# A change to a kernel

A Trainium2 kernel in raw Bass. Each change is traced through the code before it is run; then its result is given, and at the end why.

## The inputs

From the reference program:

~~~python
kernel_name = 'mk_adj_resnorm_d4_adj_r2_b1f5b5'
~~~

The reference program's inputs, by name, type and shape:

~~~text
x: float32 [128, 128, 128]
adj: float32 [128, 128, 128]
nodemask: float32 [128, 128]
L0_gnn_W: float32 [128, 128]
L0_gnn_bias: float32 [128]
L0_gnn_prelu_a: float32 []
L1_gnn_weight: float32 [128, 128]
L1_gnn_bias: float32 [128]
L2_gnn_weight: float32 [5, 128, 128]
L2_gnn_w_ih: float32 [384, 128]
L2_gnn_w_hh: float32 [384, 128]
L2_gnn_b_ih: float32 [384]
L2_gnn_b_hh: float32 [384]
L3_gnn_W1: float32 [5, 128, 256]
L3_gnn_b1: float32 [5, 256]
L3_gnn_W2: float32 [5, 256, 128]
L3_gnn_b2: float32 [5, 128]
L3_gnn_fusion_w: float32 [5]
~~~

## The kernel

This version passes the check below. Parts that the changes do not touch are left out, as marked.

~~~python
from contextlib import ExitStack
import concourse.bass as bass
from concourse import mybir
ALU = mybir.AluOpType
ACT = mybir.ActivationFunctionType
F32 = mybir.dt.float32
F32R = mybir.dt.float32r
F16 = mybir.dt.float16
AX_X = mybir.AxisListType.X
P = 128
EPS = 1e-5
RUNS = [[(0, 25)], [(0, 9)], [(0, 1), (9, 6)], [(6, 3), (12, 3)], [(3, 3), (9, 3)]]
SIZES = [sum(n for _, n in runs) for runs in RUNS]
OFFS = [sum(SIZES[:g]) for g in range(len(SIZES))]
SLOTS = sum(SIZES)
NODES = SIZES[0]
# ... lines 17 to 19 left out
def graph_stack_kernel(nc, x, adj, nodemask, w0, bias0, prelu_a, w1, bias1, gw, w_ih, w_hh,
                       b_ih, b_hh, l3_w1, l3_b1, l3_w2, l3_b2, fusion_w, out):
    B, N, D = x.shape
    L = gw.shape[0]
    G4 = 4
    STEPS_A = B // G4
    ITERS = B // (2 * G4)
    GC = 16
    STEPS_C = B // GC
# ... lines 29 to 34 stand in the diff
    GATE = 3 * D
    HC = l3_w1.shape[2] // P
    CS = GC * SLOTS
    SMALL = 6 + NG + NG * HC
    assert N == P and D == P
    an_dram = nc.dram_tensor("an_dram", (B, sum(SQ)), F32, kind="Internal").ap()
    adj_nm = adj.rearrange("s n m -> n s m")
    x_nm = x.rearrange("s n d -> n s d")
    out_nm = out.rearrange("s n d -> n s d")
    ctx = ExitStack()
    with ctx:
        def sem(name):
            return ctx.enter_context(nc.semaphore(name))
        def sb(name, shape, dt=F32, scope=ctx):
            return scope.enter_context(nc.sbuf_tensor(name, shape, dt))
        x2 = sb("x2", [P, B * D])
# ... lines 51 to 55 left out
        bih, bhh = smallT[:, 0:3], smallT[:, 3:6]
        b2T, b1T = smallT[:, 6:6 + NG], smallT[:, 6 + NG:SMALL]
        nbn = sb("nbn", [P, 1])
        brz = sb("brz", [P, 2])
        maskT = sb("maskT", [P, B])
        half = sb("half", [P, GC])
        eps = sb("eps", [P, GC])
        minus = sb("minus", [P, GC])
        wx_hi = sb("wx_hi", [P, L * GATE], F32R)
        wx_lo = sb("wx_lo", [P, L * GATE], F32R)
        wh_hi = sb("wh_hi", [P, GATE], F32R)
        wh_lo = sb("wh_lo", [P, GATE], F32R)
# ... lines 68 to 73 left out
        bank = [psum[:, i * 512:(i + 1) * 512] for i in range(8)]
# ... lines 75 to 82 left out
        adj25 = sb("adj25", [P, NODES * NODES], scope=sa)
        cmp_a = sb("cmp_a", [P, sum(SQ)], scope=sa)
        deg = sb("deg", [P, SLOTS], scope=sa)
# ... lines 86 to 111 left out
        m2 = sb("m2", [P, B // 2 * 2 * SLOTS])
        n2 = sb("n2", [P, B // 2 * 2 * SLOTS])
        X2S = [sb(f"x2s{s}", [P, G4 * D]) for s in range(2)]
# ... lines 115 to 117 left out
        YB = [sb(f"yb{s}", [P, G4 * D]) for s in range(2)]
        STB = [sb(f"stb{s}", [P, G4 * 6]) for s in range(2)]
        MVB = [sb(f"mvb{s}", [P, G4 * 2]) for s in range(2)]
        VEB = [sb(f"veb{s}", [P, G4]) for s in range(2)]
        RSB = [sb(f"rsb{s}", [P, G4]) for s in range(2)]
        sbb = ExitStack()
        A16 = [sb(f"a16_{s}", [P, G4 * N], F16, scope=sbb) for s in range(2)]
        HT = [sb(f"ht{s}", [P, G4 * N], scope=sbb) for s in range(2)]
        HT_HI = [sb(f"hth{s}", [P, G4 * N], F32R, scope=sbb) for s in range(2)]
        HT_LO = [sb(f"htl{s}", [P, G4 * N], F32R, scope=sbb) for s in range(2)]
        PT_HI = [sb(f"pth{s}", [P, G4 * N], F32R, scope=sbb) for s in range(2)]
        PT_LO = [sb(f"ptl{s}", [P, G4 * N], F32R, scope=sbb) for s in range(2)]
        HN_HI = [sb(f"hnh{s}", [P, G4 * D], F16, scope=sbb) for s in range(2)]
        HN_LO = [sb(f"hnl{s}", [P, G4 * D], F16, scope=sbb) for s in range(2)]
        RT = [sb(f"rt{s}", [P, G4 * N], scope=sbb) for s in range(2)]
        ZW = [sb(f"zw{s}", [P, G4 * N], scope=sbb) for s in range(2)]
        ZH = [sb(f"zh{s}", [P, G4 * N], scope=sbb) for s in range(2)]
# ... lines 135 to 141 left out
        YO = sb("yo", [P, 2 * GC * D])
# ... lines 143 to 171 left out
        n2_zero = sem("n2_zero")
# ... lines 173 to 186 left out
        b_ldx, b_lda, b_a16 = sem2("b_ldx"), sem2("b_lda"), sem2("b_a16")
        b_t0, b_h0 = sem2("b_t0"), sem2("b_h0")
        b_hnh, b_hnl, b_hth, b_htl = sem2("b_hnh"), sem2("b_hnl"), sem2("b_hth"), sem2("b_htl")
        b_at, b_ph, b_pl = sem2("b_at"), sem2("b_ph"), sem2("b_pl")
        b_R, b_I, b_Z = sem2("b_R"), sem2("b_I"), sem2("b_Z")
        b_r, b_t1, b_t2, b_z, b_n = sem2("b_r"), sem2("b_t1"), sem2("b_t2"), sem2("b_z"), sem2("b_n")
        b_zh, b_hn, b_q, b_h, b_tp = sem2("b_zh"), sem2("b_hn"), sem2("b_q"), sem2("b_h"), sem2("b_tp")
        b_ye, b_ym = sem2("b_ye"), sem2("b_ym")
        b_y, b_bs, b_mv, b_ve, b_rs, b_x3 = (sem2("b_y"), sem2("b_bs"), sem2("b_mv"), sem2("b_ve"),
                                             sem2("b_rs"), sem2("b_x3"))
# ... lines 197 to 209 left out
        c_out = [sem(f"c_out{i}") for i in range(2)]
# ... lines 211 to 218 left out
        def run_a(eng, role):
# ... lines 220 to 222 left out
            with eng.Fori(2, STEPS_A // 4) as j:
# ... lines 224 to 228 left out
        def run_b(eng, half_step):
            n = len(items)
            def item(i, it):
                at = it + i // n
                if isinstance(at, int) and not 0 <= at < ITERS:
# ... lines 234 to 240 stand in the diff
                    half(j, it)
            half(-1, 0)
            body(0)
# ... lines 244 to 250 stand in the diff
                step(k, lambda lag: 0 <= k - lag < STEPS_C)
        def wait_apart(eng, signal, value):
            eng.wait_ge(w_ident, 2)
            eng.wait_ge(signal, value)
        def slots(t, g):
            return t.rearrange("p (s c) -> p s c", c=SLOTS)[:, :, OFFS[g]:OFFS[g] + SIZES[g]]
        def slots2(lo, g):
            two = psum[:, lo * 512:(lo + 2) * 512].rearrange("p (b x) -> p b x", b=2)[:, :, 0:GC // 2 * SLOTS]
            return two.rearrange("p b (s c) -> p b s c", c=SLOTS)[:, :, :, OFFS[g]:OFFS[g] + SIZES[g]]
        def by_group(lo, g):
            second = 0 < g < NG - 1
            c = GC * (OFFS[g] - NODES) if second else GC * NODES if g else 0
            return bank[lo + second][:, c:c + GC * SIZES[g]]
        def grp(t, g):
            return t[:, GC * OFFS[g]:GC * (OFFS[g] + SIZES[g])]
        def per_graph(ap, g):
            return ap.rearrange("p (s n) -> p s n", n=SIZES[g])
        def cols(t, i):
            return t[:, i * P:(i + 1) * P]
# ... lines 270 to 272 left out
        def _(sp):
# ... lines 274 to 290 left out
            def load_a(k, m, has):
                if not has(0):
                    return
                if not (isinstance(k, int) and k < 4):
                    sp.wait_ge(a_xu, k - 3)
                sp.dma_start(v4(ADJ[m][:, :]), adj_nm[:, bass.ds(k * G4, G4), :]).then_inc(a_ld[m], 16)
                sp.dma_start(v4(X0[m][:, :]), x_nm[:, bass.ds(k * G4, G4), :]).then_inc(a_ld[m], 16)
            for k in range(4):
                load_a(k, k, lambda lag: True)
            sp.dma_start(adj25[:, :].rearrange("s (i j) -> s i j", i=NODES),
                         adj[:, 0:NODES, 0:NODES]).then_inc(w_ld_a25, 16)
# ... lines 302 to 306 left out
            with sp.Fori(1, STEPS_A // 4) as j:
                for m in range(4):
                    load_a(j * 4 + m, m, lambda lag: True)
            def load_b(s, it):
                if not (isinstance(it, int) and it == 0):
                    sp.wait_ge(b_t0[s], it)
                    sp.wait_ge(b_hnl[s], L * it - (L - 1))
                    sp.wait_ge(b_a16[s], it)
                q = it * 2 + s
                sp.dma_start(X2S[s][:, :], x2[:, bass.ds(q * G4 * D, G4 * D)]).then_inc(b_ldx[s], 16)
                sp.dma_start(v4(ADJR[s][:, :]), adj_nm[:, bass.ds(q * G4, G4), :]).then_inc(b_lda[s], 16)
            sp.wait_ge(w_v, W_AN)
            sp.dma_start(an_dram, anT[:, :]).then_inc(an_st, 16)
# ... lines 320 to 326 stand in the diff
            an = [an_dram[:, SQ_OFFS[g]:SQ_OFFS[g] + SQ[g]].rearrange("s (j i) -> j s i", i=SIZES[g])
                  for g in range(NG)]
            for g in range(NG):
                at = 0
                for m0, cnt in RUNS[g]:
                    for par in range(G4):
                        r, c = par * NODES + m0, par * SLOTS + OFFS[g]
                        sp.dma_start(m2v[r:r + cnt, :, c:c + SIZES[g]], an[g][at:at + cnt, par:B:G4, :])\
                          .then_inc(l3_ld, 16)
                    at += cnt
                for par in range(2):
# ... lines 338 to 344 stand in the diff
                for s in range(2):
                    sp.wait_ge(b_x3[s], (k + 1) * G4 * GC // (2 * G4))
                xv = x2[0:NODES, k * GC * D:(k + 1) * GC * D].rearrange("p (q t d) -> p q t d", t=G4, d=D)
                for t in range(G4):
                    sp.dma_start(X3Q[k % 4][t * NODES:(t + 1) * NODES, :].rearrange("p (q d) -> p q d", d=D),
                                 xv[:, :, t, :]).then_inc(c_ldx[k % 4], 16)
            for s in range(2):
                sp.wait_ge(b_t0[s], ITERS)
                sp.wait_ge(b_hnl[s], L * (ITERS - 1) + 1)
                load_c(s)
            for s in range(2):
                sp.wait_ge(b_a16[s], ITERS)
                load_c(2 + s)
            for k in range(STEPS_C + 2):
                if 4 <= k + 2 < STEPS_C:
                    sp.wait_ge(c_xq, k - 1)
                    load_c(k + 2)
                if k >= 2:
                    sp.wait_ge(c_yq, k - 1)
                    for t in range(G4):
                        sp.dma_start(out_nm[0:NODES, (k - 2) * GC + t:(k - 1) * GC:G4, :],
                                     XQ[k % 2][t * NODES:(t + 1) * NODES, :].rearrange("p (q d) -> p q d", d=D))\
                          .then_inc(c_outq[k % 2], 16)
                if 1 <= k <= STEPS_C:
# ... lines 369 to 379 stand in the diff
            nc.gpsimd.memset(ident[:, :], 0.0).then_inc(w_ident, 1)
            pool.wait_ge(w_ident, 1)
            nc.gpsimd.affine_select(out=ident[:, :], in_=ident[:, :], compare_op=ALU.not_equal, fill=1.0,
                                    base=0, pattern=[[-1, P]], channel_multiplier=1).then_inc(w_ident, 1)
            nc.gpsimd.memset(half[:, :], -0.5).then_inc(w_consts, 1)
# ... lines 385 to 393 left out
            def rstd(mv, ve, rs, n, s_mv, at, s_ve, s_rs):
                pool.wait_ge(s_mv, at)
                nc.gpsimd.tensor_tensor(ve[:, :], mv.rearrange("p (s t) -> p s t", t=2)[:, :, 1],
                                        eps[:, 0:n], ALU.add).then_inc(s_ve, 1)
                pool.wait_ge(s_ve, at)
                nc.gpsimd.tensor_tensor(rs, ve[:, :], half[:, 0:n], ALU.pow).then_inc(s_rs, 1)
            def step_a(k, m, has):
                p = m % 2
                if has(1):
# ... lines 403 to 405 left out
                    nc.gpsimd.tensor_tensor(WS0[(m - 1) % 2][:, :], UP[:, :], X0[(m - 1) % 4][:, :], ALU.add)\
                      .then_inc(a_xu, 1)
                if has(2):
                    rstd(MV0[p][:, :], VE0, RS0[p][:, :], G4, a_mv0, k - 1, a_ve0, a_rs0)
                if has(4):
                    rstd(MV1[p][:, :], VE1, RS1[p][:, :], G4, a_mv1, k - 3, a_ve1, a_rs1)
                    nc.gpsimd.tensor_tensor(NM1[p][:, :], MV1[p][:, 0:2 * G4:2], minus[:, 0:G4], ALU.mult)\
                      .then_inc(a_nmn, 1)
                    pool.wait_ge(a_rs1, k - 3)
                    pool.wait_ge(a_nmn, k - 3)
                    nc.gpsimd.tensor_tensor(NM1[p][:, :], NM1[p][:, :], RS1[p][:, :], ALU.mult)\
# ... lines 417 to 427 stand in the diff
                    pool.wait_ge(b_hth[s], n1)
                    if l == 0:
                        pool.wait_ge(b_h0[s], it + 1)
                    nc.gpsimd.tensor_tensor(HT_LO[s][:, :], HT[s][:, :], HT_HI[s][:, :].bitcast(F32),
                                            ALU.subtract).then_inc(b_htl[s], 1)
                if prev:
                    s, l, it = prev
                    n1 = it * L + l + 1
# ... lines 436 to 460 stand in the diff
                    nc.gpsimd.tensor_tensor(yo, x3, MVC[:, 2 * c0:2 * c1:2].unsqueeze(2).to_broadcast([P, ON_POOL, D]),
                                            ALU.subtract).then_inc(c_dev, 1)
                    pool.wait_ge(c_dev, k)
                    nc.gpsimd.tensor_tensor(yo, yo, RSC[:, c0:c1].unsqueeze(2).to_broadcast([P, ON_POOL, D]),
                                            ALU.mult).then_inc(c_yop, 1)
                if has(2):
                    pool.wait_ge(c_mvq, k - 1)
                    nc.gpsimd.tensor_tensor(VEQ[0:QN, :], MVQ[0:QN, 1:2 * QUADS:2], eps[0:QN, 0:QUADS], ALU.add)\
# ... lines 469 to 472 left out
                if has(0):
# ... lines 474 to 477 left out
                    rstd(MVC[:, h * GC * 2:(h + 1) * GC * 2], VEC, RSC[:, h * GC:(h + 1) * GC], GC,
# ... lines 479 to 481 left out
        def _(act):
            act.wait_ge(w_tr, 1)
            nc.scalar.activation(maskT[:, :], bank[5][:, 0:P], ACT.Copy).then_inc(w_ev, 1)
            nc.scalar.activation(wT[:, 0:3 * P], bank[6][:, 0:3 * P], ACT.Copy).then_inc(w_ev, 1)
            nc.scalar.activation(wT[:, 3 * P:7 * P], bank[4][:, :], ACT.Copy).then_inc(w_ev, 1)
            nc.scalar.activation(wT[:, 7 * P:8 * P], bank[5][:, P:2 * P], ACT.Copy).then_inc(w_ev, 1)
            nc.scalar.activation(smallT[:, :], bank[5][:, 2 * P:2 * P + SMALL], ACT.Copy).then_inc(w_ev, 1)
            nc.scalar.activation(wh_hi[:, :], bank[7][:, 0:3 * P], ACT.Copy).then_inc(w_hi, 1)
            for l in range(L):
                act.wait_ge(w_prod, l + 1)
                nc.scalar.activation(wx_hi[:, l * GATE:(l + 1) * GATE], bank[l][:, 0:GATE], ACT.Copy)\
                  .then_inc(w_hi, 1)
            act.wait_ge(w_v, W_FMX)
            nc.scalar.activation(fw[:, :], fw[:, :], ACT.Exp, bias=fmx[:, 0:1], accum_out=fsum[:, 0:1])\
              .then_inc(w_exp, 1)
            def step_a(k, m, has):
# ... lines 498 to 502 left out
                if has(0):
# ... lines 504 to 506 left out
                    nc.scalar.activation(ADJT[m][:, :], bank[0][:, :], ACT.Copy).then_inc(a_adjT, 1)
                if has(3):
                    act.wait_ge(a_y1, k - 2)
                    nc.scalar.activation(YT1[:, :], bank[3][:, :], ACT.Copy).then_inc(a_yT1, 1)
                if has(1):
                    if has(2):
                        act.wait_ge(a_w0, k - 1)
                    nc.scalar.activation(UN[:, :], bank[2][:, :], ACT.Relu, scale=-1.0).then_inc(a_un, 1)
                if has(0):
                    act.wait_ge(a_y0, k + 1)
                    nc.scalar.activation(YT0[:, :], bank[1][:, :], ACT.Copy).then_inc(a_yT0, 1)
                if has(5):
                    wait_apart(act, a_nm1, k - 4)
                    p = (m - 5) % 2
                    for i in range(G4):
                        last = nc.scalar.activation(x2[:, bass.ds(((k - 5) * G4 + i) * D, D)],
                                                    cols(WS1[p], i), ACT.Identity,
                                                    bias=NM1[p][:, i:i + 1], scale=RS1[p][:, i:i + 1])
# ... lines 525 to 549 stand in the diff
                    nc.scalar.activation(RT[s][:, :], bank[4 * s][:, :], ACT.Sigmoid,
                                         bias=brz[:, 0:1]).then_inc(b_r[s], 1)
# ... lines 552 to 573 stand in the diff
            def apply_c(k, some):
                h = k % 2
                for i in some:
                    c = h * GC + i
                    last = nc.scalar.activation(YO[:, c * D:(c + 1) * D],
                                                x2[:, (k * GC + i) * D:(k * GC + i + 1) * D],
                                                ACT.Identity, bias=NMC[:, c:c + 1], scale=RSC[:, c:c + 1])
                last.then_inc(c_yoh, 1)
            def step_c(k, has):
# ... lines 583 to 589 stand in the diff
                    nc.scalar.activation(SP_T[:, :].rearrange("p (b x) -> p b x", b=2),
                                         psum[:, 2 * 512:4 * 512].rearrange("p (b x) -> p b x", b=2)[:, :, 0:CS // 2],
                                         ACT.Copy).then_inc(c_st, 1)
                if has(1):
                    act.wait_ge(c_n, k)
                    nc.scalar.activation(TN[0:2 * SLOTS, :], psum[0:2 * SLOTS, 6 * 512:8 * 512], ACT.Copy)\
                      .then_inc(c_tn, 1)
                if has(0):
                    act.wait_ge(c_h[0], k + 1)
                    for g in range(NG):
                        last = nc.scalar.activation(grp(HID[0], g), by_group(0, g), ACT.Relu,
                                                    bias=b1T[:, g * HC:g * HC + 1])
                    last.then_inc(c_rh[0], 1)
                if has(1):
                    act.wait_ge(c_o, k)
                    ov = OT[:, :].rearrange("p (b s c) -> p b s c", b=2, c=NODES)
                    oa = OA[:, :].rearrange("p (b s c) -> p b s c", b=2, c=ADDED)
                    for g in range(NG):
                        c = OFFS[g] - NODES
                        nc.scalar.activation(oa[:, :, :, c:c + SIZES[g]] if g else ov, slots2(2, g), ACT.Relu,
                                             bias=nwb2[:, g:g + 1], scale=nw[:, g:g + 1]).then_inc(c_ro, 1)
                    apply_c(k - 1, range(ON_ACT // 2, ON_ACT))
                if has(0):
                    act.wait_ge(c_t, k + 1)
                    for g in TT_ON_ACT:
                        last = nc.scalar.activation(slots(TT[:, :], g), per_graph(by_group(4, g), g), ACT.Copy)
                    last.then_inc(c_tt, 1)
            for s in range(2):
                act.wait_ge(b_tp[s], ITERS * L)
            run_c(step_c)
        @block.vector
        def _(dve):
            def norm(tile, st, mv, n, s_in, at, s_bs, s_mv):
                wait_apart(dve, s_in, at)
                for i in range(n):
                    last = nc.vector.bn_stats(st[:, 6 * i:6 * i + 6], tile[:, i * D:(i + 1) * D])
                last.then_inc(s_bs, 1)
                wait_apart(dve, s_bs, at)
                for i in range(n):
                    last = nc.vector.bn_aggr(mv[:, 2 * i:2 * i + 2], st[:, 6 * i:6 * i + 6])
                last.then_inc(s_mv, 1)
            def apply(dst, tile, mv, rs, n, s_rs, at, s_out):
                dve.wait_ge(s_rs, at)
                for i in range(n):
                    last = nc.vector.tensor_scalar(dst(i), tile[:, i * D:(i + 1) * D], mv[:, 2 * i:2 * i + 1],
                                                   rs[:, i:i + 1], ALU.subtract, ALU.mult)
                last.then_inc(s_out, 1)
            dve.wait_ge(w_hi, 1)
            nc.vector.tensor_tensor(wh_lo[:, :], bank[7][:, 0:3 * P], wh_hi[:, :].bitcast(F32),
                                    ALU.subtract).then_inc(w_lo, 1)
            for l in range(L):
                dve.wait_ge(w_hi, l + 2)
                sl = slice(l * GATE, (l + 1) * GATE)
                nc.vector.tensor_tensor(wx_lo[:, sl], bank[l][:, 0:GATE], wx_hi[:, sl].bitcast(F32),
                                        ALU.subtract).then_inc(w_lo, 1)
            dve.wait_ge(w_ld_bias, 16 * 5)
            dve.wait_ge(w_zero, 3)
            nc.vector.tensor_scalar(nalpha[:, :], alpha[:, :], -1.0, None, ALU.mult).then_inc(w_bias, 1)
# ... lines 648 to 652 left out
            for i in range(2):
                nc.vector.tensor_tensor(v4(bias_kn[i][32:33, :]),
                                        bias_in[i][32:33, :].unsqueeze(1).to_broadcast([1, G4, D]),
                                        bias_hi[i][32:33, :].bitcast(F32).unsqueeze(1).to_broadcast([1, G4, D]),
                                        ALU.subtract).then_inc(w_bias, 1)
# ... lines 658 to 684 left out
            for g in range(NG):
                last = nc.vector.tensor_reduce(deg[:, OFFS[g]:OFFS[g] + SIZES[g]], ca[g], AX_X, ALU.add)
            link(last)
            link(nc.vector.tensor_scalar(deg0[:, :], deg[:, :], 0.0, None, ALU.is_equal))
            link(nc.vector.tensor_tensor(deg[:, :], deg[:, :], deg0[:, :], ALU.add))
            link(nc.vector.tensor_scalar(deg0[:, :], deg0[:, :], -1.0, 1.0, ALU.mult, ALU.add))
            dve.wait_ge(w_pow, 1)
            link(nc.vector.tensor_tensor(dinv[:, :], dinv[:, :], deg0[:, :], ALU.mult))
            an = [anT[:, SQ_OFFS[g]:SQ_OFFS[g] + SQ[g]].rearrange("s (j i) -> s j i", i=SIZES[g])
                  for g in range(NG)]
            for g in range(NG):
                d = dinv[:, OFFS[g]:OFFS[g] + SIZES[g]]
                last = nc.vector.tensor_tensor(an[g], ca[g].rearrange("s i j -> s j i"),
                                               d.unsqueeze(1).to_broadcast([P, SIZES[g], SIZES[g]]), ALU.mult)
            link(last)
            for g in range(NG):
                d = dinv[:, OFFS[g]:OFFS[g] + SIZES[g]]
                last = nc.vector.tensor_tensor(an[g], an[g],
                                               d.unsqueeze(2).to_broadcast([P, SIZES[g], SIZES[g]]), ALU.mult)
# ... lines 704 to 706 left out
            link(nc.vector.tensor_scalar(nw[:, :], fw[:, :], fsum[:, 0:1], None, ALU.mult))
            link(nc.vector.tensor_tensor(nwb2[:, :], nw[:, :], b2T[:, :], ALU.mult))
            assert count[0] == W_ALL
            def step_a(k, m, has):
                if has(1):
                    dve.wait_ge(a_un, k)
                    dve.wait_ge(a_xu, k)
                    nc.vector.scalar_tensor_tensor(WS0[(m - 1) % 2][:, :], UN[:, :], nalpha[:, 0:1],
                                                   WS0[(m - 1) % 2][:, :], ALU.mult, ALU.add).then_inc(a_w0, 1)
                if has(2):
                    p = m % 2
                    apply(lambda i: cols(X1[(m - 2) % 4], i), WS0[p], MV0[p], RS0[p], G4, a_rs0, k - 1, a_x1)
                if has(3):
# ... lines 720 to 723 left out
                    nc.vector.tensor_tensor(WS1[p][:, :], bank[4][:, :], X1[(m - 3) % 4][:, :], ALU.add)\
                      .then_inc(a_w1, 1)
                if has(1):
                    p = (m - 1) % 2
                    norm(WS0[p], ST0, MV0[p], G4, a_w0, k, a_bs0, a_mv0)
                if has(3):
# ... lines 730 to 738 stand in the diff
                    nc.vector.tensor_scalar(A16[s][:, :], ADJR[s][:, :], 0.0, None, ALU.not_equal)\
                      .then_inc(b_a16[s], 1)
# ... lines 741 to 769 stand in the diff
                    dve.wait_ge(b_ph[s], n1)
                    nc.vector.tensor_tensor(PT_LO[s][:, :], bank[4 * s + 3][:, :],
                                            PT_HI[s][:, :].bitcast(F32), ALU.subtract).then_inc(b_pl[s], 1)
# ... lines 773 to 799 stand in the diff
                    h = (k + 1) % 2
                    wait_apart(dve, c_rs, k)
                    nc.vector.scalar_tensor_tensor(NMC[:, h * GC:(h + 1) * GC],
                                                   MVC[:, h * GC * 2:(h + 1) * GC * 2:2], -1.0,
                                                   RSC[:, h * GC:(h + 1) * GC], ALU.mult, ALU.mult)\
                      .then_inc(c_nm, 1)
                if has(2):
# ... lines 807 to 810 left out
                    nc.vector.tensor_tensor(xq[0:QN, :], bank[0][0:QN, :], X3Q[(k - 2) % 4][0:QN, :], ALU.add)\
                      .then_inc(c_xq, 1)
                    wait_apart(dve, c_xq, k - 1)
                    for i in range(QUADS):
                        last = nc.vector.bn_stats(STQ[0:QN, 6 * i:6 * i + 6], xq[0:QN, i * D:(i + 1) * D])
                    last.then_inc(c_bsq, 1)
                    wait_apart(dve, c_bsq, k - 1)
                    for i in range(QUADS):
                        last = nc.vector.bn_aggr(MVQ[0:QN, 2 * i:2 * i + 2], STQ[0:QN, 6 * i:6 * i + 6])
                    last.then_inc(c_mvq, 1)
                if has(0):
                    for s in range(2):
                        dve.wait_ge(b_x3[s], (k + 1) * G4 * GC // (2 * G4))
                    for i in range(GC):
                        last = nc.vector.bn_stats(STC[:, 6 * i:6 * i + 6], x2[:, (k * GC + i) * D:(k * GC + i + 1) * D])
# ... lines 826 to 830 left out
                    for i in range(GC):
                        c = k % 2 * GC + i
                        last = nc.vector.bn_aggr(MVC[:, 2 * c:2 * c + 2], STC[:, 6 * i:6 * i + 6])
                    last.then_inc(c_mv, 1)
                if has(2):
                    xq = XQ[k % 2]
                    wait_apart(dve, c_rsq, k - 1)
                    for i in range(QUADS):
                        last = nc.vector.tensor_scalar(xq[0:QN, i * D:(i + 1) * D], xq[0:QN, i * D:(i + 1) * D],
                                                       MVQ[0:QN, 2 * i:2 * i + 1], RSQ[0:QN, i:i + 1],
                                                       ALU.subtract, ALU.mult)
                    last.then_inc(c_yq, 1)
                if has(0):
                    dve.wait_ge(c_h[1], k + 1)
                    for g in range(NG):
                        last = nc.vector.tensor_scalar(grp(HID[1], g), by_group(6, g),
                                                       b1T[:, g * HC + 1:g * HC + 2], 0.0, ALU.add, ALU.max)
                    last.then_inc(c_rh[1], 1)
                if has(1):
# ... lines 850 to 852 left out
                    for done, (n0, cnt, at) in enumerate(ADDS):
                        if done == ADDS_FREE:
                            dve.wait_ge(c_add, (k - 1) * len(ADDS) + done)
                        nc.vector.tensor_tensor(ov[:, :, n0:n0 + cnt], ov[:, :, n0:n0 + cnt],
                                                oa[:, :, at:at + cnt], ALU.add).then_inc(c_add, 1)
# ... lines 858 to 864 left out
        def _(pe):
# ... lines 866 to 890 left out
            def step_a(k, m, has):
# ... lines 892 to 903 left out
                if has(3):
                    mp = (m - 3) % 4
                    pe.wait_ge(a_x1, k - 2)
                    four(bank[3], lambda i: cols(X1[mp], i), lambda i: cols(ADJT[mp], i), a_y1)
                if has(0):
                    pe.wait_ge(a_adjT, k + 1)
                    four(bank[1], lambda i: cols(X0[m], i), lambda i: cols(ADJT[m], i), a_y0)
                if has(3):
# ... lines 912 to 914 left out
                    four(bank[4], lambda i: cols(YT1, i), lambda i: w1_sb[:, :], a_z1, bias_kn[1])
            run_a(pe, step_a)
            W2 = 2 * SLOTS
            def support(k):
                pe.wait_ge(c_ldx[k % 4], 16 * G4 * (k // 4 + 1))
                w4 = G4 * SLOTS
                for q in range(QUADS):
                    c = q % 2 * w4
                    last = mm(bank[2 + q // 2][:, c:c + w4], X3Q[k % 4][0:QN, q * D:(q + 1) * D],
                              m2[0:QN, (k * QUADS + q) * w4:(k * QUADS + q + 1) * w4], start=True, stop=True)
                last.then_inc(c_s, 1)
            def hi_passes(dst, w_h, w_l, col, h, start):
                mm(dst[:, :], w_h[:, col:col + P], h[:, :], start=start, stop=False)
                mm(dst[:, :], w_l[:, col:col + P], h[:, :], start=False, stop=False)
            def lo_pass(dst, w_h, col, lo, stop):
                return mm(dst[:, :], w_h[:, col:col + P], lo[:, :], start=False, stop=stop)
            def start(s, it):
                pe.wait_ge(b_ldx[s], 16 * it + 16)
                if not (isinstance(it, int) and it == 0):
                    pe.wait_ge(b_h[s], it * L)
                for i in range(G4):
                    last = nc.tensor.transpose(cols(bank[4 * s + 2], i), cols(X2S[s], i), ident[:, :])
                last.then_inc(b_t0[s], 1)
            def half_b(cur, prev, nxt, tails):
                if cur:
                    s, l, it = cur
                    n0 = it * L + l
                    n1 = n0 + 1
                    first = isinstance(n0, int) and n0 == 0
                    g = l * GATE
                    b_r0, b_z1, b_n2, b_m3 = bank[4 * s:4 * s + 4]
                    pe.wait_ge(b_hth[s], n1)
                    if not first:
                        pe.wait_ge(b_z[s], n0)
                    hi_passes(b_z1, wh_hi, wh_lo, P, HT_HI[s], True)
                    if l == 0:
                        pe.wait_ge(b_a16[s], it + 1)
                    if not first:
                        pe.wait_ge(b_t2[s], n0)
                    pe.wait_ge(b_hnh[s], n1)
# ... lines 955 to 980 stand in the diff
                    s, l, it = prev
                    if not cur:
                        pe.wait_ge(l3_ld, 16 * L3_LOADS)
                        pe.wait_ge(b_h[0], ITERS * L)
                        pe.wait_ge(b_t2[0], ITERS * L)
                        support(0)
                    pe.wait_ge(b_h[s], it * L + l + 1)
                    for i in range(G4):
                        last = nc.tensor.transpose(cols(bank[4 * s], i), cols(HT[s], i), ident[:, :])
# ... lines 990 to 997 stand in the diff
            def step_c(k, has):
                if has(2):
                    pe.wait_ge(c_add, (k - 1) * len(ADDS))
                    for q in range(QUADS):
# ... lines 1002 to 1015 left out
                def hid(c, lo):
                    for g in range(NG):
                        last = mm(by_group(lo, g), v1[:, (g * HC + c) * P:(g * HC + c + 1) * P],
                                  slots(SP_T[:, :], g), start=True, stop=True)
                    last.then_inc(c_h[c], 1)
                if has(0):
                    pe.wait_ge(c_st, k + 1)
                    if k == 0:
                        pe.wait_ge(b_ye[0], ITERS)
                        pe.wait_ge(b_z[0], ITERS * L)
# ... lines 1026 to 1028 left out
                if has(1):
                    pe.wait_ge(c_tn, k)
                    for i in range(PAIRS):
                        c = i % (PAIRS // 2) * W2
                        last = mm(bank[2 + i // (PAIRS // 2)][:, c:c + W2], TN[0:W2, i * P:(i + 1) * P],
                                  n2[0:W2, ((k - 1) * PAIRS + i) * W2:((k - 1) * PAIRS + i + 1) * W2],
                                  start=True, stop=True)
                    last.then_inc(c_o, 1)
                if has(0):
                    if k == 0:
                        pe.wait_ge(b_h[1], ITERS * L)
                        pe.wait_ge(b_t2[1], ITERS * L)
                    hid(1, 6)
                    if k == 0:
                        pe.wait_ge(b_ye[1], ITERS)
                        pe.wait_ge(b_z[1], ITERS * L)
# ... lines 1045 to 1048 left out
                                      grp(HID[c], g), start=c == 0 and g < 2, stop=c == HC - 1 and g >= NG - 2,
                                      skip_group_check=True)
                    last.then_inc(c_t, 1)
            run_c(step_c)
W_BRZ, W_FMX, W_DEG, W_AN, W_ALL = 2, 4, 9, 13, 16
# ... lines 1054 to 1059 stand in the diff
        'L3_gnn_W2', 'L3_gnn_b2', 'L3_gnn_fusion_w']
def kernel(**inputs):
    import numpy as _np
    import concourse.bacc as _bacc
    from concourse import mybir as _mybir
# ... lines 1065 to 1078 left out
~~~

## The check

Each version is built for the chip and then run in the instruction-level simulator with its race detector on. The run must end, and the outputs must be finite and agree with the reference within bounds. A version can fail by a data race, a semaphore race, a deadlock, NaN or inf, wrong values, a read of memory that it has not written, or a refusal by the build. The simulator fills memory that was never written with NaN and refuses most reads of bytes that still belong to an earlier tile.

## Change 1, to the kernel above

~~~diff
--- before.py
+++ after.py
@@ -29,6 +29,7 @@
     PAIRS = GC // 2
     QUADS = GC // G4
     QN = G4 * NODES
+    ROWS_LO = 32
     ADDED = SLOTS - NODES
     ON_POOL = 8
     ON_ACT = GC - ON_POOL
@@ -234,7 +235,7 @@
                     return None
                 return (*items[i % n], at)
             def half(j, it):
-                tails = [t if t and t[1] == L - 1 else None for t in (item(j - d, it) for d in (2, 3, 4, 5))]
+                tails = [t if t and t[1] == L - 1 else None for t in (item(j - d, it) for d in range(9))]
                 half_step(item(j, it), item(j - 1, it), item(j + 1, it), tails)
             def body(it):
                 for j in range(n):
@@ -244,7 +245,7 @@
             with eng.Fori(1, ITERS - 1) as it:
                 body(it)
             body(ITERS - 1)
-            for j in range(5):
+            for j in range(8):
                 half(n + j, ITERS - 1)
         def run_c(step):
             for k in range(STEPS_C + 2):
@@ -320,7 +321,9 @@
             sp.wait_ge(a_x2, STEPS_A)
             for s in range(2):
                 load_b(s, 0)
-            sp.wait_ge(n2_zero, 4)
+            for s in range(2):
+                load_b(s, 1)
+            sp.wait_ge(n2_zero, 2 * ZERO_PARTS)
             sp.wait_ge(an_st, 16)
             n2v = n2[:, :].rearrange("p (q c) -> p q c", c=2 * SLOTS)
             m2v = m2[:, :].rearrange("p (q c) -> p q c", c=G4 * SLOTS)
@@ -338,7 +341,7 @@
                     r = par * SLOTS + OFFS[g]
                     sp.dma_start(n2v[r:r + SIZES[g], :, r:r + SIZES[g]], an[g][:, par:B:2, :])\
                       .then_inc(l3_ld, 16)
-            with sp.Fori(1, ITERS) as it:
+            with sp.Fori(2, ITERS) as it:
                 for s in range(2):
                     load_b(s, it)
             def load_c(k):
@@ -369,11 +372,12 @@
                     sp.wait_ge(c_yoh, 2 * k)
                     sp.wait_ge(c_yop, k)
                     h = (k + 1) % 2
-                    sp.dma_start(out_nm[NODES:N, (k - 1) * GC:k * GC, :],
-                                 YO[NODES:N, h * GC * D:(h + 1) * GC * D].rearrange("p (s d) -> p s d", s=GC))\
-                      .then_inc(c_out[h], 16)
+                    for lo, hi in ((ROWS_LO, N), (NODES, ROWS_LO)):
+                        sp.dma_start(out_nm[lo:hi, (k - 1) * GC:k * GC, :],
+                                     YO[lo:hi, h * GC * D:(h + 1) * GC * D].rearrange("p (s d) -> p s d", s=GC))\
+                          .then_inc(c_out[h], 16)
             for i in range(2):
-                sp.wait_ge(c_out[i], 16 * (STEPS_C // 2))
+                sp.wait_ge(c_out[i], 32 * (STEPS_C // 2))
                 sp.wait_ge(c_outq[i], 16 * G4 * (STEPS_C // 2))
         @block.gpsimd
         def _(pool):
@@ -417,11 +421,14 @@
                       .then_inc(a_nm1, 1)
             run_a(pool, step_a)
             pool.wait_ge(a_x2, STEPS_A)
-            for h in range(2):
-                w = B // 2 * SLOTS
-                nc.gpsimd.memset(n2[:, h * w:(h + 1) * w], 0.0).then_inc(n2_zero, 1)
-                nc.gpsimd.memset(m2[:, h * w:(h + 1) * w], 0.0).then_inc(n2_zero, 1)
+            def zero_part(part):
+                w = B * SLOTS // ZERO_PARTS
+                nc.gpsimd.memset(n2[:, part * w:(part + 1) * w], 0.0).then_inc(n2_zero, 1)
+                nc.gpsimd.memset(m2[:, part * w:(part + 1) * w], 0.0).then_inc(n2_zero, 1)
             def half_b(cur, prev, nxt, tails):
+                if tails[6]:
+                    s, l, it = tails[6]
+                    rstd(MVB[s][:, :], VEB[s], RSB[s][:, :], G4, b_mv[s], it + 1, b_ve[s], b_rs[s])
                 if cur:
                     s, l, it = cur
                     n1 = it * L + l + 1
@@ -436,25 +443,27 @@
                     pool.wait_ge(b_z[s], n1)
                     nc.gpsimd.tensor_tensor(ZH[s][:, :], ZW[s][:, :], HT[s][:, :], ALU.mult)\
                       .then_inc(b_zh[s], 1)
-                if tails[0]:
-                    s, l, it = tails[0]
+                    if isinstance(it, int) and it == 0 and 2 * l + s < ZERO_PARTS:
+                        zero_part(2 * l + s)
+                if tails[3]:
+                    s, l, it = tails[3]
+                    q = it * 2 + s
+                    wait_apart(pool, b_ym[s], it + 1)
+                    nc.gpsimd.tensor_tensor(YB[s][:, :], YB[s][:, :], x2[:, bass.ds(q * G4 * D, G4 * D)],
+                                            ALU.add).then_inc(b_y[s], 1)
+                if tails[2]:
+                    s, l, it = tails[2]
                     q = it * 2 + s
                     wait_apart(pool, b_ye[s], it + 1)
                     nc.gpsimd.tensor_tensor(v4(YB[s][:, :]), v4(YB[s][:, :]),
                                             maskT[:, bass.ds(q * G4, G4)].unsqueeze(2).to_broadcast([P, G4, D]),
                                             ALU.mult).then_inc(b_ym[s], 1)
-                    wait_apart(pool, b_ym[s], it + 1)
-                    nc.gpsimd.tensor_tensor(YB[s][:, :], YB[s][:, :], x2[:, bass.ds(q * G4 * D, G4 * D)],
-                                            ALU.add).then_inc(b_y[s], 1)
-                if tails[2]:
-                    s, l, it = tails[2]
-                    rstd(MVB[s][:, :], VEB[s], RSB[s][:, :], G4, b_mv[s], it + 1, b_ve[s], b_rs[s])
             run_b(pool, half_b)
             def step_c(k, has):
                 if has(1):
                     wait_apart(pool, c_rs, k)
                     if k >= 3:
-                        pool.wait_ge(c_out[(k + 1) % 2], 16 * ((k - 1) // 2))
+                        pool.wait_ge(c_out[(k + 1) % 2], 32 * ((k - 1) // 2))
                     c0, c1 = (k + 1) % 2 * GC + ON_ACT, (k + 1) % 2 * GC + GC
                     yo = YO[:, c0 * D:c1 * D].rearrange("p (s d) -> p s d", d=D)
                     x3 = x2[:, ((k - 1) * GC + ON_ACT) * D:k * GC * D].rearrange("p (s d) -> p s d", d=D)
@@ -525,25 +534,25 @@
                     last.then_inc(a_x2, 1)
             run_a(act, step_a)
             def half_b(cur, prev, nxt, tails):
-                if tails[0]:
-                    s, l, it = tails[0]
-                    act.wait_ge(b_tp[s], it * L + L)
-                    nc.scalar.activation(YB[s][:, :], bank[4 * s][:, :], ACT.Copy).then_inc(b_ye[s], 1)
                 if prev:
                     s, l, it = prev
                     act.wait_ge(b_Z[s], it * L + l + 1)
                     nc.scalar.activation(ZW[s][:, :], bank[4 * s + 1][:, :], ACT.Sigmoid,
                                          bias=brz[:, 1:2]).then_inc(b_z[s], 1)
+                    act.wait_ge(b_t2[s], it * L + l + 1)
+                    nc.scalar.activation(bank[4 * s + 2][:, :], RT[s][:, :], ACT.Tanh, bias=nbn[:, 0:1], scale=-1.0)\
+                      .then_inc(b_n[s], 1)
                 if cur:
                     s, l, it = cur
                     act.wait_ge(b_at[s], it * L + l + 1)
                     nc.scalar.activation(PT_HI[s][:, :], bank[4 * s + 3][:, :], ACT.Copy)\
                       .then_inc(b_ph[s], 1)
-                if prev:
-                    s, l, it = prev
-                    act.wait_ge(b_t2[s], it * L + l + 1)
-                    nc.scalar.activation(bank[4 * s + 2][:, :], RT[s][:, :], ACT.Tanh, bias=nbn[:, 0:1], scale=-1.0)\
-                      .then_inc(b_n[s], 1)
+                if nxt and nxt[1] == 0:
+                    s, l, it = nxt
+                    act.wait_ge(b_ldx[s], 16 * it + 16)
+                    if not (isinstance(it, int) and it == 0):
+                        act.wait_ge(b_at[s], it * L)
+                    nc.scalar.activation(HN_HI[s][:, :], X2S[s][:, :], ACT.Copy).then_inc(b_hnh[s], 1)
                 if cur:
                     s, l, it = cur
                     act.wait_ge(b_R[s], it * L + l + 1)
@@ -552,22 +561,24 @@
                 if nxt:
                     s, l, it = nxt
                     if l == 0:
-                        act.wait_ge(b_ldx[s], 16 * it + 16)
-                        if not (isinstance(it, int) and it == 0):
-                            act.wait_ge(b_at[s], it * L)
-                        nc.scalar.activation(HN_HI[s][:, :], X2S[s][:, :], ACT.Copy).then_inc(b_hnh[s], 1)
                         act.wait_ge(b_t0[s], it + 1)
                         nc.scalar.activation(HT_HI[s][:, :], bank[4 * s + 2][:, :], ACT.Copy)\
                           .then_inc(b_hth[s], 1)
-                        if not (isinstance(it, int) and it == 0):
-                            act.wait_ge(b_tp[s], it * L)
-                        nc.scalar.activation(HT[s][:, :], bank[4 * s + 2][:, :], ACT.Copy).then_inc(b_h0[s], 1)
                     else:
                         act.wait_ge(b_h[s], it * L + l)
                         nc.scalar.activation(HT_HI[s][:, :], HT[s][:, :], ACT.Copy).then_inc(b_hth[s], 1)
                         act.wait_ge(b_tp[s], it * L + l)
                         nc.scalar.activation(HN_HI[s][:, :], bank[4 * s][:, :], ACT.Copy)\
                           .then_inc(b_hnh[s], 1)
+                if tails[1]:
+                    s, l, it = tails[1]
+                    act.wait_ge(b_tp[s], it * L + L)
+                    nc.scalar.activation(YB[s][:, :], bank[4 * s][:, :], ACT.Copy).then_inc(b_ye[s], 1)
+                if nxt and nxt[1] == 0:
+                    s, l, it = nxt
+                    if not (isinstance(it, int) and it == 0):
+                        act.wait_ge(b_tp[s], it * L)
+                    nc.scalar.activation(HT[s][:, :], bank[4 * s + 2][:, :], ACT.Copy).then_inc(b_h0[s], 1)
             act.wait_ge(w_v, W_BRZ)
             act.wait_ge(a_x2, STEPS_A)
             run_b(act, half_b)
@@ -583,7 +594,7 @@
                 if has(1):
                     wait_apart(act, c_nm, k)
                     if k >= 3:
-                        act.wait_ge(c_out[(k + 1) % 2], 16 * ((k - 1) // 2))
+                        act.wait_ge(c_out[(k + 1) % 2], 32 * ((k - 1) // 2))
                     apply_c(k - 1, range(ON_ACT // 2))
                 if has(0):
                     act.wait_ge(c_s, k + 1)
@@ -730,9 +741,34 @@
                     p = (m - 3) % 2
                     norm(WS1[p], ST1, MV1[p], G4, a_w1, k - 2, a_bs1, a_mv1)
             run_a(dve, step_a)
+            def apply_b(tail, graphs):
+                s, l, it = tail
+                wait_apart(dve, b_rs[s], it + 1)
+                for i in graphs:
+                    nc.vector.tensor_scalar(x2[:, bass.ds(((it * 2 + s) * G4 + i) * D, D)], cols(YB[s], i),
+                                            MVB[s][:, 2 * i:2 * i + 1], RSB[s][:, i:i + 1],
+                                            ALU.subtract, ALU.mult).then_inc(b_x3[s], 1)
             def half_b(cur, prev, nxt, tails):
-                if nxt and nxt[1] == 0:
-                    s, l, it = nxt
+                if cur and cur[1] == 0:
+                    s, l, it = cur
+                    dve.wait_ge(b_hnh[s], it * L + 1)
+                    nc.vector.tensor_tensor(HN_LO[s][:, :], X2S[s][:, :], HN_HI[s][:, :], ALU.subtract)\
+                      .then_inc(b_hnl[s], 1)
+                if tails[5]:
+                    s, l, it = tails[5]
+                    wait_apart(dve, b_y[s], it + 1)
+                    for i in range(G4):
+                        last = nc.vector.bn_stats(STB[s][:, 6 * i:6 * i + 6], cols(YB[s], i))
+                    last.then_inc(b_bs[s], 1)
+                if prev:
+                    s, l, it = prev
+                    n1 = it * L + l + 1
+                    dve.wait_ge(b_r[s], n1)
+                    dve.wait_ge(b_hn[s], n1)
+                    nc.vector.scalar_tensor_tensor(RT[s][:, :], bank[4 * s + 2][:, :], bhh[:, 2:3],
+                                                   RT[s][:, :], ALU.add, ALU.mult).then_inc(b_t1[s], 1)
+                if cur and cur[1] == 0:
+                    s, l, it = cur
                     dve.wait_ge(b_lda[s], 16 * it + 16)
                     if not (isinstance(it, int) and it == 0):
                         dve.wait_ge(b_at[s], it * L)
@@ -741,29 +777,30 @@
                 if prev:
                     s, l, it = prev
                     n1 = it * L + l + 1
-                    dve.wait_ge(b_r[s], n1)
-                    dve.wait_ge(b_hn[s], n1)
-                    nc.vector.scalar_tensor_tensor(RT[s][:, :], bank[4 * s + 2][:, :], bhh[:, 2:3],
-                                                   RT[s][:, :], ALU.add, ALU.mult).then_inc(b_t1[s], 1)
-                if cur:
-                    s, l, it = cur
-                    n1 = it * L + l + 1
-                    dve.wait_ge(b_hnh[s], n1)
-                    nc.vector.tensor_tensor(HN_LO[s][:, :], X2S[s][:, :] if l == 0 else bank[4 * s][:, :],
-                                            HN_HI[s][:, :], ALU.subtract).then_inc(b_hnl[s], 1)
-                if prev:
-                    s, l, it = prev
-                    n1 = it * L + l + 1
                     dve.wait_ge(b_t1[s], n1)
                     dve.wait_ge(b_I[s], n1)
                     nc.vector.tensor_tensor(RT[s][:, :], bank[4 * s + 3][:, :], RT[s][:, :], ALU.add)\
                       .then_inc(b_t2[s], 1)
-                if tails[1]:
-                    s, l, it = tails[1]
-                    wait_apart(dve, b_y[s], it + 1)
+                if cur and cur[1] > 0:
+                    s, l, it = cur
+                    n1 = it * L + l + 1
+                    dve.wait_ge(b_hnh[s], n1)
+                    nc.vector.tensor_tensor(HN_LO[s][:, :], bank[4 * s][:, :], HN_HI[s][:, :], ALU.subtract)\
+                      .then_inc(b_hnl[s], 1)
+                if tails[5]:
+                    s, l, it = tails[5]
+                    wait_apart(dve, b_bs[s], it + 1)
                     for i in range(G4):
-                        last = nc.vector.bn_stats(STB[s][:, 6 * i:6 * i + 6], cols(YB[s], i))
-                    last.then_inc(b_bs[s], 1)
+                        last = nc.vector.bn_aggr(MVB[s][:, 2 * i:2 * i + 2], STB[s][:, 6 * i:6 * i + 6])
+                    last.then_inc(b_mv[s], 1)
+                if prev:
+                    s, l, it = prev
+                    n1 = it * L + l + 1
+                    n = bank[4 * s + 2][:, :]
+                    dve.wait_ge(b_z[s], n1)
+                    dve.wait_ge(b_n[s], n1)
+                    nc.vector.scalar_tensor_tensor(n, ZW[s][:, :], 1.0, n, ALU.subtract, ALU.mult)\
+                      .then_inc(b_q[s], 1)
                 if cur:
                     s, l, it = cur
                     n1 = it * L + l + 1
@@ -773,27 +810,14 @@
                 if prev:
                     s, l, it = prev
                     n1 = it * L + l + 1
-                    n = bank[4 * s + 2][:, :]
-                    dve.wait_ge(b_z[s], n1)
-                    dve.wait_ge(b_n[s], n1)
-                    nc.vector.scalar_tensor_tensor(n, ZW[s][:, :], 1.0, n, ALU.subtract, ALU.mult)\
-                      .then_inc(b_q[s], 1)
                     dve.wait_ge(b_zh[s], n1)
                     dve.wait_ge(b_q[s], n1)
-                    nc.vector.tensor_tensor(HT[s][:, :], n, ZH[s][:, :], ALU.add).then_inc(b_h[s], 1)
-                if tails[3]:
-                    s, l, it = tails[3]
-                    wait_apart(dve, b_rs[s], it + 1)
-                    for i in range(G4):
-                        nc.vector.tensor_scalar(x2[:, bass.ds(((it * 2 + s) * G4 + i) * D, D)], cols(YB[s], i),
-                                                MVB[s][:, 2 * i:2 * i + 1], RSB[s][:, i:i + 1],
-                                                ALU.subtract, ALU.mult).then_inc(b_x3[s], 1)
-                if tails[1]:
-                    s, l, it = tails[1]
-                    wait_apart(dve, b_bs[s], it + 1)
-                    for i in range(G4):
-                        last = nc.vector.bn_aggr(MVB[s][:, 2 * i:2 * i + 2], STB[s][:, 6 * i:6 * i + 6])
-                    last.then_inc(b_mv[s], 1)
+                    nc.vector.tensor_tensor(HT[s][:, :], bank[4 * s + 2][:, :], ZH[s][:, :], ALU.add)\
+                      .then_inc(b_h[s], 1)
+                if tails[6]:
+                    apply_b(tails[6], range(G4 // 2))
+                if tails[8]:
+                    apply_b(tails[8], range(G4 // 2, G4))
             run_b(dve, half_b)
             def step_c(k, has):
                 if has(1):
@@ -955,26 +979,26 @@
                     for i in range(G4):
                         mm(cols(b_m3, i), cols(HN_HI[s], i), cols(A16[s], i), start=i == 0, stop=False,
                            skip_group_check=True)
+                    if l == 0:
+                        pe.wait_ge(b_h0[s], it + 1)
+                    hi_passes(b_n2, wh_hi, wh_lo, 2 * P, HT_HI[s], True)
                     pe.wait_ge(b_hnl[s], n1)
                     for i in range(G4):
                         last = mm(cols(b_m3, i), cols(HN_LO[s], i), cols(A16[s], i), start=False, stop=i == G4 - 1,
                                   skip_group_check=True)
                     last.then_inc(b_at[s], 1)
-                    if l == 0:
-                        pe.wait_ge(b_h0[s], it + 1)
-                    hi_passes(b_n2, wh_hi, wh_lo, 2 * P, HT_HI[s], True)
                     if l == 0 and not first:
                         pe.wait_ge(b_ye[s], it)
                     hi_passes(b_r0, wh_hi, wh_lo, 0, HT_HI[s], True)
+                    pe.wait_ge(b_htl[s], n1)
+                    lo_pass(b_n2, wh_hi, 2 * P, HT_LO[s], True).then_inc(b_hn[s], 1)
+                    lo_pass(b_r0, wh_hi, 0, HT_LO[s], False)
                     pe.wait_ge(b_ph[s], n1)
                     hi_passes(b_r0, wx_hi, wx_lo, g, PT_HI[s], False)
-                    pe.wait_ge(b_htl[s], n1)
-                    lo_pass(b_r0, wh_hi, 0, HT_LO[s], False)
+                    lo_pass(b_z1, wh_hi, P, HT_LO[s], False)
                     pe.wait_ge(b_pl[s], n1)
                     lo_pass(b_r0, wx_hi, g, PT_LO[s], True).then_inc(b_R[s], 1)
-                    lo_pass(b_z1, wh_hi, P, HT_LO[s], False)
                     hi_passes(b_m3, wx_hi, wx_lo, g + 2 * P, PT_HI[s], True)
-                    lo_pass(b_n2, wh_hi, 2 * P, HT_LO[s], True).then_inc(b_hn[s], 1)
                 if nxt and nxt[1] == 0:
                     start(nxt[0], nxt[2])
                 if prev:
@@ -990,8 +1014,8 @@
                     last.then_inc(b_tp[s], 1)
                 if cur:
                     s, l, it = cur
+                    lo_pass(b_m3, wx_hi, g + 2 * P, PT_LO[s], True).then_inc(b_I[s], 1)
                     hi_passes(b_z1, wx_hi, wx_lo, g + P, PT_HI[s], False)
-                    lo_pass(b_m3, wx_hi, g + 2 * P, PT_LO[s], True).then_inc(b_I[s], 1)
                     lo_pass(b_z1, wx_hi, g + P, PT_LO[s], True).then_inc(b_Z[s], 1)
             pe.wait_ge(a_x2, STEPS_A)
             run_b(pe, half_b)
@@ -1054,6 +1078,7 @@
 ADDS = [(0, 9, 0), (9, 6, 10), (0, 1, 9), (6, 3, 16), (12, 3, 19), (3, 3, 22), (9, 3, 25)]
 ADDS_FREE = 2
 TT_ON_ACT, TT_ON_DVE = (0, 4), (1, 2, 3)
+ZERO_PARTS = 8
 L3_LOADS = 4 * sum(len(r) for r in RUNS) + 2 * NG
 _INS = ['x', 'adj', 'nodemask', 'L0_gnn_W', 'L0_gnn_bias', 'L0_gnn_prelu_a', 'L1_gnn_weight', 'L1_gnn_bias',
         'L2_gnn_weight', 'L2_gnn_w_ih', 'L2_gnn_w_hh', 'L2_gnn_b_ih', 'L2_gnn_b_hh', 'L3_gnn_W1', 'L3_gnn_b1',
~~~

### Trace

1. The hunks, in order.
- `ROWS_LO = 32` is added.
- `tails` becomes `range(9)`, so `tails[d]` is `item(j - d)`. The epilogue grows to 8 halves.
- SP issues `load_b(s, 1)` before the `n2_zero` wait, which becomes `2 * ZERO_PARTS`. Its Fori starts at 2.
- The YO store splits in two, and the `c_out` counts go from 16 to 32.
- Pool zeroes n2/m2 in eight parts inside `half_b`. Its tails move to distances 2, 3 and 6.
- Act reorders Tanh, HN_HI, HT_HI, HT and YB.
- DVE moves A16 and HN_LO to `cur`, puts stats at distance 5 and apply at distances 6 and 8.
- PE moves the bank 4s+2 passes earlier and reorders 4s, 4s+1 and 4s+3.
- `ZERO_PARTS = 8`.

2. Item indices. In `body(0)` and `half(-1, 0)`, a negative `at` gives None. In the Fori, `at = it + i // n`. With j=0 and d=8, `i // n` is -1 when n >= 8, so `at` is `it - 1 >= 0`. The epilogue reaches j = n+7, where `tails[8]` is item n-1. Every tail fires once.

3. Zero parts. The new test sits after ZH, inside `if prev:`. Its condition is `isinstance(it, int) and it == 0 and 2 * l + s < ZERO_PARTS`. With integers, `prev` covers only items 0..n-2, because item n-1 becomes `prev` in the first Fori half, where `it` is symbolic. Does part 7 ever run? It is item 7 if the items alternate streams inside l (`items` is left out, but prev/nxt sharing a stream in `half_b` matches that).
- With L=4, n=8, item 7 would be missed. `n2_zero` would stop at 14 and SP would wait for 16 for ever.
- With L=5, n=10, item 7 is `prev` in half 8 of `body(0)`, and the count reaches 16.

4. Which L? The setup is left out. `wT` receives 3 blocks from bank 6, 4 from bank 4 and 1 from bank 5, eight in all. w_hh stays in bank 7, read directly as `wh_hi`. The products `bank[l][:, 0:GATE]` need `w_ih` transposed (3 blocks) and each `gw[l]` transposed (L blocks). 3 + L = 8 gives L = 5. The other visible weights, `w1_sb` and `v1`, are used untransposed. This is an inference, but the counts fit, and it leaves the zeroing complete. Coverage: w = B*SLOTS/8, and eight parts fill the B*SLOTS columns of both tiles. The memsets still follow `pool.wait_ge(a_x2, STEPS_A)`.

5. SP order. `load_b(0, 1)` waits b_t0[0]>=1, b_hnl[0]>=1 and b_a16[0]>=1, supplied by halves -1 and 0. `load_b(1, 1)` needs half 1. The loads for it=0 are already issued. SP then waits for 16 zero increments, complete at half 8 of iteration 0, with iteration 1's inputs on their way. `load_b(s, 2)` comes after. No cycle. X2S readers: the transpose (b_t0), HN_HI (before b_hnl) and HN_LO (b_hnl), all waited on.

6. YO store. Rows 32..127 and 25..31 cover 25..127. Each step adds 32 to one parity. At k=3, h=0 and the wait is 32*1, which is both DMAs of step 1. The Trainium skill's DMA page warns that intermediate counts prove nothing when DMAs share a semaphore. Here each wait is for the full total issued so far. The final wait, 32*(STEPS_C//2), agrees.

7. PE, bank 4s+2. The earlier `hi_passes(b_n2, ...)` writes it before b_hnl. For l>0 the last readers end at b_h, which Act's b_hth follows, and PE waited b_hth. For l=0 its readers are HT_HI (b_hth) and HT (b_h0), both waited on. Could DVE's HN_LO still be reading? It reads X2S or bank 4s, and the 4s passes remain behind b_hnl. Closed.

8. b_hn now comes before the HT_LO passes into 4s and 4s+1. Can HT_HI or HT_LO be overwritten early? The next HT_HI needs b_h, which needs b_q, then b_z, then b_Z, the item's last matmul. HT_LO follows b_hth. Closed by `dve.wait_ge(b_z[s], n1)`. For l=0, `start` waits b_h.

9. Bank 4s+3. The A passes start after b_t2; `hi_passes(b_m3, ..., True)` follows b_pl, hence both evictions; b_I closes the group before DVE reads it. Bank 4s+1 still waits b_z before its start, and b_Z follows its last pass. PT_HI/PT_LO are rewritten only after a later b_at, and matmuls complete in program order.

10. Act and DVE at l=0. HN_HI waits b_ldx and b_at>=it*L, so PE and DVE are done with the old HN tiles. HN_LO waits b_hnh>=it*L+1. A16 waits b_lda and b_at>=it*L, and PE still waits b_a16>=it+1. HT waits b_tp>=it*L, and bank 4s+2 is protected by b_h0.

11. Cycles inside a half.
- DVE t1 needs b_r and b_hn of `prev`, produced one half earlier.
- A16 needs b_lda and an older b_at. t2 needs b_I, from the half before.
- Act's Z needs the previous half's b_Z, and its Tanh needs t2.
- DVE's HN_LO for l>0 needs b_hnh from the previous half. PE then gives b_at, Act PT_HI, DVE PT_LO, PE b_R.
- DVE's q comes before PT_LO and needs only Z and Tanh, which Act issues first. ZH needs b_z.
- Then come b_h, PE's start and transpose, Act's HT_HI, YB and HT.

Each wait points to an earlier half or an earlier stage.

12. YB lifetime. With the last item at J: Act writes at J+1, Pool masks at J+2 and adds at J+3, DVE stats run at J+5, rstd at J+6, apply at J+6 and J+8. The next Act write is J+n+1. It waits b_tp, which needs the b_h DVE issues after the J+8 apply. The skill calls the VectorE queue strict FIFO, but its DRAIN warning covers a read after a write; here the reads precede a later op's write elsewhere by many waited stages. At J+n+1 the chain also passes `b_t1` and `b_q` waits. MVB is rewritten at J+n+5 and RSB after that b_mv. Bank 4s is protected by `pe.wait_ge(b_ye[s], it)`.

13. b_x3 still gains 4 per iteration per stream, in order: 2 at J+6, 2 at J+8. `load_c(0)` needs 8, iterations 0 and 1. PE's `support(0)` waits for that before the last b_tp. With adj slices of B rows loaded across [P, ...], B looks like 128 and ITERS 16, so this arrives early. In-place x2 writes follow b_rs, hence b_y, after Pool's read. Both streams' tails end before DVE enters `run_c`.

14. Weighing. The reordered accumulation, split store and longer tails all close. The riskiest new code is the zeroing under `prev` with an integer `it`, which hangs if L=4 and finishes if L=5; the eight `wT` blocks point to L=5. The riskiest new access is the late read of YB in `tails[8]`, closed by Act's `act.wait_ge(b_tp[s], it * L + L)`. The forecast is a pass.

Verdict before the run: it passes the check (chance of passing: 85 in 100).

### Result

The version passed the check. It also gave the right result on a Trainium2 chip.

## Why change 1 passed

A near version deadlocked:

~~~text
DeadlockException: Deadlock detected!
simulate(): machine quiescent with 33 timeline(s) still parked — deadlock:
  core 0 I-1855: parked on SemWait { wait: SyncWait { sync_type: semaphore, id: 249, ant_name: Some("c_out0"), wait_mode: sem_ge_imm, wait_value: Some(32), wait_reg: None }, receive_overhead_ns: 8 }
  core 0 I-302: parked on SemWait { wait: SyncWait { sync_type: semaphore, id: 248, ant_name: Some("c_yq"), wait_mode: sem_ge_imm, wait_value: Some(2), wait_reg: None }, receive_overhead_ns: 0 }
[cut]
~~~

From that version to this one:

~~~diff
--- before.py
+++ after.py
@@ -373,7 +373,8 @@
                     sp.wait_ge(c_yop, k)
                     h = (k + 1) % 2
-                    sp.dma_start(out_nm[NODES:N, (k - 1) * GC:k * GC, :],
-                                 YO[NODES:N, h * GC * D:(h + 1) * GC * D].rearrange("p (s d) -> p s d", s=GC))\
-                      .then_inc(c_out[h], 16)
+                    for lo, hi in ((ROWS_LO, N), (NODES, ROWS_LO)):
+                        sp.dma_start(out_nm[lo:hi, (k - 1) * GC:k * GC, :],
+                                     YO[lo:hi, h * GC * D:(h + 1) * GC * D].rearrange("p (s d) -> p s d", s=GC))\
+                          .then_inc(c_out[h], 16)
             for i in range(2):
                 sp.wait_ge(c_out[i], 32 * (STEPS_C // 2))
~~~

The easiest place to break was the YO store, where one count is shared between an increment and several waits. The passing version issues two DMAs per step, for `((ROWS_LO, N), (NODES, ROWS_LO))`, each with `.then_inc(c_out[h], 16)`. So each step adds 32 to its parity. Pool and Act wait `32 * ((k - 1) // 2)` from k = 3, and SP ends on `32 * (STEPS_C // 2)`.

The near version kept these 32-based waits but issued one DMA for `NODES:N`, adding 16. At k = 3 the semaphore `c_out0` has been raised only by the store of step k = 1, so it holds 16. The message shows one instruction parked on `c_out0` with `wait_value: Some(32)`, and another on `c_yq` at 2. The `c_yq` wait likely follows from the first: SP waits for it at k = 3, and the engines that lead to it are likely stalled behind the `c_out` wait. The message does not name the engines.

The deciding rule comes from the code and the message: a `sem_ge_imm` wait passes only if the increments issued can reach its value. Each wait here equals the full total of the parity's stores so far, so partial DMA counts cannot satisfy it.

The trace in hindsight. The forecast was right. Step 6 decided the place the near version broke: "Each step adds 32 to one parity. At k=3, h=0 and the wait is 32*1", which recounts correctly, as does the final wait. Step 1 is wrong in one detail, "DVE moves A16 and HN_LO to `cur`": only A16 moves, from `nxt`; HN_LO was already under `cur` and is only split and reordered. Nothing later rests on that detail. The waits listed in step 11 hold against the printed code. Step 3 rested on a left-out line, `items`, and step 4 inferred L = 5 from eight `wT` blocks. Step 13 guessed B and ITERS. The pass settles that all 16 zero increments arrive and that the longer tails finish.

To carry over. When a DMA store is split or merged, recount the increments per step against every wait on that semaphore, in each engine and at the end of the kernel.
